# Selective state-space layer with top-2 expert routing, batches software-pipelined

A Trainium2 kernel in raw Bass, and a series of changes to it. Each change is traced through the code, then its result is given.

Eight batches pass through a software pipeline: while batch `w.b` runs its state scan, the epilogue of batch `w.e` (output projection, norm, top-2 experts, store) and the prologue of batch `w.p` (input projection, convolution, step sizes) run between the scan steps. `plan` places the pieces in rows under a cost budget `ROOM`, and `parts` gives each engine its pieces, shifted by the lags in `LAG`, one row per scan quarter; `SEG_FIRST` and `SEG_LAST` have a single row. In each row of the other segments ACT computes `dA`, Pool computes `dbu`, DVE scans them, PE transposes the state into `hTp`, and DVE adds it into `y`; the row's pieces follow or lie between. PE's pieces use three PSUM banks in rotation, handed over with `bank_full` and `bank_taken`. Semaphore counts order all shared buffers, several of which serve more than one piece.

## The inputs

The reference program's inputs, by name, type and shape:

~~~text
L0_attn_hidden_states: float32 [8, 512, 512]
L0_attn_in_proj_w: float32 [2048, 512]
L0_attn_conv_w: float32 [1024, 4]
L0_attn_conv_b: float32 [1024]
L0_attn_x_proj_w: float32 [64, 1024]
L0_attn_dt_proj_w: float32 [1024, 32]
L0_attn_dt_proj_b: float32 [1024]
L0_attn_A_log: float32 [1024, 16]
L0_attn_D: float32 [1024]
L0_attn_out_proj_w: float32 [512, 1024]
L0_ffn_gate_w: float32 [8, 512]
L0_ffn_expert_w: float32 [8, 512, 512]
L0_ffn_expert_b: float32 [8, 512]
~~~

## The kernel

This version passes the check below. Parts that the changes do not touch are left out, as marked.

~~~python
from contextlib import ExitStack
import concourse.bass as bass
from concourse import mybir
ALU = mybir.AluOpType
ACT = mybir.ActivationFunctionType
F32 = mybir.dt.float32
U32 = mybir.dt.uint32
I32 = mybir.dt.int32
AX = mybir.AxisListType
P = 128
NB = 8
L = 512
DM = 512
DI = 2 * DM
NS = 16
RANK = DM // 16
TAPS = 4
NE = 8
TOP = 2
KD = DM // P
ND = DI // P
NT = L // P
KX = RANK + 2 * NS
HALF = DI // DM
EPS = 1e-5
TILES = (TOP * L + NE * (P - 1)) // P
FORI = 3
USES_BANK = ("z", "yT", "out", "x1T", "gate", "count", "rank", "wT", "bias", "xsT", "moe", "x", "xproj", "Ct", "yinit", "dt")
QUARTERS = ND // 2
STEPS = NS * QUARTERS
NH = HALF * NT
BANKS = 3
Z_SLOTS = 4
def each(name, n):
    return [(name, j) for j in range(n)]
def by_half(name):
    return [(name, h, t) for h in range(HALF) for t in range(NT)]
EPI = [("load_res",)] + by_half("out") + by_half("yT") + by_half("z") + [("ln1",), ("ln1x",)] + each("x1T", NT) \
    + [("gate",), ("count",), ("rank",), ("place",)] + each("scatter", NT) + [("load_E",), ("route",), ("wT",)] + each("xsT", TILES) \
    + each("bias", NT) + each("moe", TILES) + each("gather", NT) + each("combine", NT) + [("ln2",), ("ln2x",), ("store",)]
PRO = [("load_hx",)] + each("x", ND) + each("sig", ND) + [("load_hz",)] + each("xproj", 2) + [("Ct",)] + each("skip", ND) + each("yinit", ND) + each("dt", ND)
def needs(x):
    name, k = x[0], x[-1] if len(x) == 2 else 0
    i = x[1] * NT + x[2] if len(x) == 3 else None
    def half(name, i):
        return (name, i // NT, i % NT)
    if name == "z":
        return [(half("yT", i - Z_SLOTS), 0), (half("z", i - 1), 2 if i == NT else 0)]
    if name == "yT":
        return [(half("z", i), 3), (half("out", i - 4), 0)]
    if name == "out":
        return [(half("yT", i), 2), (half("out", i - 1), 2 if i == NT else 0)]
    return {
        "ln1": [(half("out", HALF * NT - 1), 1)], "ln1x": [(("ln1",), 3)], "x1T": [(("ln1x",), 1 + (k > 1))], "gate": [(("x1T", NT - 1), 2)],
        "count": [(("gate",), 3)], "rank": [(("count",), 0)], "place": [(("rank",), 1)], "scatter": [(("place",), 2 + (k == NT - 1))],
        "load_E": [(("place",), 1)], "route": [(("place",), 1)], "wT": [(("route",), 1)],
        "bias": [(("wT",), 2), (("scatter", NT - 1), 3), (("bias", k - 1), 3)] if name == "bias" else [],
        "xsT": [(("scatter", NT - 1), 3), (("xsT", k - 2), 2), (("moe", k - 4), 0)] if name == "xsT" else [],
        "moe": [(("xsT", k), 2), (("moe", k - 2), 2)] if name == "moe" else [],
        "gather": [(("moe", TILES - 1), 3)], "combine": [(("gather", NT - 1), 2 + k // 2)], "ln2": [(("combine", NT - 1), 0)],
        "ln2x": [(("ln2",), 2)], "store": [(("ln2x",), 0)],
        "load_hx": [(half("z", HALF * NT - 1), 0)], "load_hz_e": [(half("z", HALF * NT - 1), 0)],
        "x": [(("load_hx",), 3), (("x", k - 1), 1), (("x", k - 2), 3)] if name == "x" else [],
        "sig": [(("x", k), 3)], "load_hz": [(("x", ND - 1), 0)], "xproj": [(("sig", ND - 1), 4)], "Ct": [(("xproj", 1), 2)],
        "yinit": [(("skip", k), 1)] if name == "yinit" else [],
        "skip": [(("sig", ND - 1), 4) if k < 3 else (("yinit", k - 3), 1)] if name == "skip" else [],
        "dt": [(("xproj", 1), 2), (("yinit", ND - 1), 1), (("dt", k - 1), 1), (("dt", k - 2), 3)] if name == "dt" else [],
    }.get(name, [])
SHARES = {"z": 4, "x": 4, "out": 4, "moe": 4, "xproj": 4}
COST = {"yT": 0.5, "x1T": 0.5, "xsT": 0.5, "yinit": 0.5, "gate": 0.4, "count": 0.1, "rank": 0.2, "Ct": 0.1}
ROOM = 4.4
LAG = {
    "act": {"sig": 0, "skip": 0, "gate": 2, "ln1": 2},
    "dve": {"x": 1, "z": 2, "ln1": 0, "ln1x": 0, "place": 0, "route": 0, "combine": 0, "ln2": 0, "ln2x": 0},
    "pool": {"sig": 2, "scatter": 0, "gather": 0, "dt": 4},
}
DEFAULT_LAG = {"sp": 0, "act": 1, "dve": 1, "pool": 1}
def plan(pieces):
    shares, through, waiting, users, over, at = [], {}, list(pieces), [], 0.0, 0
    def can_start(x):
        if x in users:
            return True
        if x[0] in USES_BANK and len(users) >= BANKS and through.get(users[-BANKS], at) >= at:
            return False
        return all(p not in pieces or (p in through and through[p] + d <= at) for p, d in needs(x))
    while waiting:
        room, row = ROOM + min(over, 0.0), []
        while room > 0:
            x = next((x for x in waiting if can_start(x)), None)
            if x is None:
                break
            waiting.remove(x)
            if x[0] in USES_BANK:
                begun = sum(y == x for r in shares for y, _ in r)
                users += [x] if not begun else []
                for share in range(begun, SHARES.get(x[0], 1)):
                    if room <= 0:
                        waiting.insert(0, x)
                        break
                    row.append((x, share))
                    room -= COST.get(x[0], 1.0)
                else:
                    through[x] = at
            else:
                through[x] = at
        over = room
        shares.append(row)
        at += 1
    return shares, through
class Segment:
    def __init__(self, pieces, blocks, next_blocks, steps=STEPS):
        self.shares, self.through = plan(pieces)
        self.steps = steps
        self.use = {x: k for k, x in enumerate(x for row in self.shares for x, share in row if share == 0)}
        self.blocks = blocks
        self.place = {x: (s, k) for s in range(2) for k, x in enumerate(blocks[s])}
        self.after = {x: (blocks[s] + next_blocks[s:s + 1])[k + 1:k + 2] for x, (s, k) in self.place.items()}
    def parts(self, engine):
        rows = [[] for _ in range(self.steps or 1)]
        if engine == "pe":
            parts = [(at, x) for at, row in enumerate(self.shares) for x in row]
        else:
            parts = sorted(((at + LAG.get(engine, {}).get(x[0], DEFAULT_LAG[engine]), x) for x, at in self.through.items()), key=lambda p: p[0])
        for at, x in parts:
            rows[min(len(rows) - 1, at)].append(x)
        return rows
def slots(*parts):
    return [sum([p[s] for p in parts], []) for s in range(2)]
W_ZO = [[("Wz", 0), ("Wz", 1)], [("Wo", 0), ("Wo", 1)]]
W_X = [[("Wx", 0)], [("Wx", 1)]]
W_E = [[("We", k) for k in range(1, TILES, 2)], [("We", k) for k in range(0, TILES, 2)]]
FIRST_X, FIRST_ZO = [("Wx", 0), ("Wx", 1)], [("Wz", 0), ("Wo", 0)]
FULL = EPI[:EPI.index(("xsT", 0))] + PRO + EPI[EPI.index(("xsT", 0)):]
SEG_FIRST = Segment([x for x in PRO if x != ("load_hz",)], W_X, FIRST_X, 0)
SEG_PRO = Segment(PRO, W_X, FIRST_ZO)
SEG_FULL = Segment(FULL, slots(W_ZO, W_X, W_E), FIRST_ZO)
SEG_EPI = Segment(EPI + [("load_hz_e",)], slots(W_ZO, W_E), FIRST_ZO)
SEG_LAST = Segment(EPI, slots(W_ZO, W_E), [], 0)
PRO_USES, EPI_USES = len(SEG_PRO.use) // BANKS, len(SEG_EPI.use) // BANKS
PRO_W, EPI_W = [len(x) for x in SEG_PRO.blocks], [len(x) for x in SEG_EPI.blocks]
assert len(SEG_PRO.use) == BANKS * PRO_USES and len(SEG_EPI.use) == BANKS * EPI_USES
def block_of(piece):
    name = piece[0]
    if name == "z":
        return ("Wz", piece[1]), piece[2] == NT - 1
    if name == "out":
        return ("Wo", piece[1]), piece[2] == NT - 1
    if name == "moe":
        return ("We", piece[1]), True
    if name == "x":
        return ("Wx", piece[1] // KD), piece[1] % KD == KD - 1
    return None, False
LAST_READER = {block_of(x)[0]: x for x in PRO + EPI if block_of(x)[1]}
class When:
    def __init__(self, seg, b, odd, bank_base, w_base):
        self.seg, self.b, self.odd = seg, b, odd
        self.e, self.p = b - 1, b + 1
        self.bank_base, self.w_base = bank_base, w_base
    def bank(self, piece):
        k = self.seg.use[piece]
        return k % BANKS, self.bank_base + k // BANKS + 1
    def weights(self, block):
        s, k = self.seg.place[block]
        return s, self.w_base[s] + (k + 1)
def periods(engine, period, last):
    def w_base(pros, epis):
        return [pros * PRO_W[s] + epis * EPI_W[s] for s in range(2)]
# ... lines 168 to 177 left out
def build(nc, hid, hidT, w_inT, conv_w, conv_b, w_xT, w_dtT, dt_b, A_log, D, w_outT, gateT, w_expT, exp_b, ident_c, before_c, ramp_c, out):
    with ExitStack() as ctx:
        def sb(name, shape, dt=F32):
            return ctx.enter_context(nc.sbuf_tensor(name, shape, dt))
        def sem(name):
            return ctx.enter_context(nc.semaphore(name))
        def pair(name):
            return [sem(f"{name}{s}") for s in range(2)]
# ... lines 186 to 227 left out
        den = sb("den", [P, NT])
        mix = sb("mix", [P, NT, TOP])
        hit_w = sb("hit_w", [P, NT, TOP, NE])
        wt = sb("wt", [P, NT, NE])
        over = sb("over", [P, NE, NT])
        tiles = sb("tiles", [P, NE])
        end = sb("end", [P, NE])
        begin = sb("begin", [P, NE])
        row = sb("row", [P, NT, NE])
        hit_row = sb("hit_row", [P, NT, TOP, NE])
        place = sb("place", [P, NT, TOP], U32)
        past = sb("past", [1, TILES, NE])
        owner = sb("owner", [1, TILES])
        tile_expert = sb("tile_expert", [1, TILES], I32)
        ysb = [sb("ysb", [P, DM])[:, :], xpre[1][:, TAPS - 1:]]
        third = [side[0][:, :], side[1][:, :], xpre[0][:, TAPS - 1:]]
        zy = [xpre[0][:, TAPS - 1:], xpre[1][:, TAPS - 1:], zs[0][:, :], zs[1][:, :]]
        dA = [ctx.enter_context(nc.psum_tensor(f"dA{s}", [P, L], F32)) for s in range(2)]
        hTp = [ctx.enter_context(nc.psum_tensor(f"hTp{s}", [P, DM], F32)) for s in range(3)]
        bank = [ctx.enter_context(nc.psum_tensor(f"bank{s}", [P, 512], F32)) for s in range(BANKS)]
        b_dram = nc.dram_tensor("b_scratch", (NB, NS, L), F32).ap()
        xs_dram = nc.dram_tensor("sorted_tokens", (TILES * P, DM), F32).ap()
        ys_dram = nc.dram_tensor("sorted_results", (TILES * P, DM), F32).ap()
        const_in = sem("const_in")
        negA_ready = sem("negA_ready")
        pads_ready = sem("pads_ready")
        w_loaded = pair("w_loaded")
        hidT_in = sem("hidT_in")
        res_in = sem("res_in")
        bank_full = [sem(f"bank_full{s}") for s in range(BANKS)]
        bank_taken = [sem(f"bank_taken{s}") for s in range(BANKS)]
# ... lines 259 to 297 left out
        seen, seen_sp, seen_pool = sem("seen"), sem("seen_sp"), sem("seen_pool")
        def tok(t):
            return slice(t * P, (t + 1) * P)
        def block_src(block):
            kind, h = block
            cols = slice(h * DM, (h + 1) * DM)
            if kind == "Wx":
                src = w_inT[:, cols]
            elif kind == "Wz":
                src = w_inT[:, DI + h * DM:DI + (h + 1) * DM]
            elif kind == "Wo":
                src = w_outT[cols, :]
            else:
                src = w_expT[h]
            return src.rearrange("(k p) n -> p k n", p=P)
        NCONST = 12
        def tile_slot(k):
            return k % 2, k // 2 + 1, (TILES + 1 - k % 2) // 2
        def choices(t):
            return tokT[:, t, :], (zs[0][:, :], zs[1][:, :], ysb[0], xpre[0][:, TAPS - 1:])[t]
        blk = ctx.enter_context(nc.Block())
        @blk.sync
        def _(sync):
# ... lines 321 to 331 left out
            sync.wait_ge(pads_ready, 5)
            sync.dma_start(xs_dram.rearrange("(k p) c -> p k c", p=P), ysb[0].unsqueeze(1).broadcast_to((P, TILES, DM))).then_inc(xs_zeroed, 16)
            def load_B(b, n):
                sync.dma_start(Bbc[n % 2][:, :], b_dram[b, n:n + 1, :].broadcast_to((P, L))).then_inc(b_loaded[n % 2], 16)
            def load_expert(w, k):
                sync.sem_inc(seen_sp, 1)
                e = sync.value_load(tile_expert[0:1, k:k + 1], min_val=0, max_val=NE - 1)
                s = w.weights(("We", k))[0]
                sync.dma_start(wslot[s][:, :, :], block_src(("We", e))).then_inc(w_loaded[s], 16)
            def load_tokens(k):
                s = k % 2
                sync.dma_start(zs[s][:, :], xs_dram[k * P:(k + 1) * P, :]).then_inc(xs_in[s], 16)
            def piece(w, x):
# ... lines 345 to 364 left out
                elif name == "store":
                    for t in range(NT):
                        sync.wait_ge(out_ready, w.e * NT + (t + 1))
                        sync.dma_start(out[w.e, tok(t), :], res[:, t, :]).then_inc(out_stored, 16)
                elif name == "load_E":
                    sync.wait_ge(owner_ready, w.e + 1)
# ... lines 371 to 403 left out
            def period(w):
                for step, pieces in enumerate(w.seg.parts("sp")):
                    n, q = step // QUARTERS, step % QUARTERS
                    if w.seg.steps and q == 0:
                        if not (w.seg is SEG_PRO and n == 0):
                            sync.wait_ge(dbu_done, w.b * (NS * ND) + n * ND)
                        if n + 1 < NS:
                            load_B(w.b, n + 1)
                        elif w.seg is not SEG_EPI:
                            load_B(w.p, 0)
                    for x in pieces:
                        piece(w, x)
                if w.seg is SEG_FIRST:
                    sync.wait_ge(b_stored, 16)
                    load_B(w.p, 0)
# ... lines 419 to 421 left out
        def _(pe):
            def accumulate(dst, lhs, rhs, n, share=None):
                for k in range(n) if share is None else range(n * share // 4, n * (share + 1) // 4):
                    mm = nc.tensor.matmul(dst, lhs(k), rhs(k), start=(k == 0), stop=(k == n - 1))
                return mm
            def state_part(G, n, i, first):
                g, t = i // NT, i % NT
                if t == 0:
                    pe.wait_ge(scan_done, G * ND + (g + 1) * KD)
                if not (first and n == 0 and i < 3):
                    pe.wait_ge(acc_done, G * NH + (i - 2 if i >= 3 else (-1, 0, -2)[i]))
                for j in range(KD):
                    mm = nc.tensor.transpose(hTp[i % 3][:, tok(j)], hst[n % 2][:, g * KD + j, tok(t)], ident[:, :])
                mm.then_inc(hT_done, 1)
            def piece(w, x, share):
                name = x[0]
# ... lines 438 to 442 left out
                if block:
                    slot_w, loads = w.weights(block)
                    W = wslot[slot_w]
                    if share == 0:
                        pe.wait_ge(w_loaded[slot_w], loads * 16)
                if name == "x":
                    j = x[1]
                    if j == 0 and share == 0:
                        pe.wait_ge(hidT_in, 16 if w.seg is SEG_FIRST else w.p * 32)
                    mm = accumulate(ps[:, :], lambda k: W[:, k, tok(j % KD)], lambda k: hT[:, k, :], KD, share)
                elif name == "xproj":
                    c = slice(x[1] * (L // 2), (x[1] + 1) * (L // 2))
                    if share == 0:
                        pe.wait_ge(x_ready, w.p * ND + ND)
                    mm = accumulate(ps[0:KX, c], lambda k: w_x[:, k, :], lambda k: u[1 - w.odd][:, k, c], ND, share)
                elif name == "Ct":
                    sx, vx = w.bank(("xproj", 1))
                    pe.wait_ge(bank_taken[sx], vx)
                    for t in range(NT):
                        mm = nc.tensor.matmul(ps[:, t * NS:(t + 1) * NS], xdbl[0:KX, tok(t)], ident[0:KX, RANK + NS:KX], start=True, stop=True)
                elif name == "yinit":
                    j = x[1]
                    pe.wait_ge(xd_ready, w.p * ND + (j + 1))
                    for t in range(NT):
                        mm = nc.tensor.transpose(ps[:, tok(t)], third[j % 3][:, tok(t)], ident[:, :])
                elif name == "dt":
                    j = x[1]
                    mm = nc.tensor.matmul(ps[:, :], w_dt[:, j * P:(j + 1) * P], xdbl[0:RANK, :], start=True, stop=True)
                elif name == "z":
                    t = x[2]
                    if x[1] == 0 and t == 0 and share == 0:
                        pe.wait_ge(hidT_in, 2 * NB * 16 if w.seg is SEG_LAST else w.e * 32 + 48)
                    mm = accumulate(ps[:, :], lambda k: hT[:, k, tok(t)], lambda k: W[:, k, :], KD, share)
                elif name == "yT":
                    h, t = x[1], x[2]
                    pe.wait_ge(yg_done, w.e * (HALF * NT) + (h * NT + t + 1))
                    for k in range(KD):
                        mm = nc.tensor.transpose(ps[:, tok(k)], zy[t][:, tok(k)], ident[:, :])
                elif name == "out":
                    h, t = x[1], x[2]
                    sy, vy = w.bank(("yT", h, t))
                    if share == 0:
                        pe.wait_ge(bank_taken[sy], vy)
                    mm = accumulate(ps[:, :], lambda k: tokT[:, k, tok(t)], lambda k: W[:, k, :], KD, share)
                elif name == "x1T":
# ... lines 488 to 491 left out
                elif name == "gate":
                    for t in (NT - 2, NT - 1):
                        sy, vy = w.bank(("x1T", t))
                        pe.wait_ge(bank_taken[sy], vy)
                    for t in range(NT):
                        mm = accumulate(ps[:, t * NE:(t + 1) * NE], lambda k: tokT[:, k, tok(t)], lambda k: gate[:, k, :], KD)
# ... lines 498 to 501 left out
                elif name == "bias":
                    t = x[1]
                    sy, vy = w.bank(("wT",))
                    pe.wait_ge(bank_taken[sy], vy)
                    mm = nc.tensor.matmul(ps[:, :], wTs[:, tok(t)], expb, start=True, stop=True)
                elif name == "count":
# ... lines 508 to 527 left out
                if share == SHARES.get(name, 1) - 1:
                    mm.then_inc(bank_full[s], 1)
            def period(w):
                first = w.seg is SEG_PRO
                for step, pieces in enumerate(w.seg.parts("pe")):
                    n, q = step // QUARTERS, step % QUARTERS
                    m = n if q == 3 else n - 1
                    parts = (2 * ((q + 1) % QUARTERS), 2 * ((q + 1) % QUARTERS) + 1)
                    if not w.seg.steps or (first and m < 0):
                        parts = ()
                    for i in parts[:1]:
                        state_part(w.b * NS + m, m % NS, i, first)
                    for x, share in pieces:
                        piece(w, x, share)
                    for i in parts[1:]:
                        state_part(w.b * NS + m, m % NS, i, first)
            def last(w):
                for i in range(2, NH):
                    state_part(NB * NS - 1, NS - 1, i, False)
                period(w)
# ... lines 548 to 551 left out
        def _(act):
            nc.scalar.preload_act_table_set("natural_log_exp_and_others")
            act.wait_ge(const_in, 16 * NCONST)
            nc.scalar.activation(negA[:, :, :], negA[:, :, :], ACT.Exp).then_inc(negA_ready, 1)
            act.wait_ge(negA_ready, 2)
            act.wait_ge(pads_ready, 3)
            def rsqrt(w, base):
                act.wait_ge(mv_ready, w.e * (2 * NT) + (base + 1) * NT)
                nc.scalar.activation(lnv[:, :], mv[:, :, 1], ACT.Ln, bias=eps[:, 0:1]).then_inc(lnv_ready, 1)
                act.wait_ge(lnv_ready, w.e * 2 + (base + 1))
                nc.scalar.activation(rstd[:, :], lnv[:, :], ACT.Exp, scale=-0.5).then_inc(rstd_ready, 1)
            def piece(w, x):
                name = x[0]
# ... lines 565 to 568 left out
                if name == "x":
# ... lines 570 to 572 left out
                    nc.scalar.activation(u[1 - w.odd][:, j, :], ps[:, :], ACT.Identity, bias=cb[:, j:j + 1], scale=cw[:, j, TAPS - 1:TAPS])
                    nc.scalar.activation(xpre[j % 2][:, TAPS - 1:], ps[:, :], ACT.Copy).then_inc(bank_taken[s], 1)
                elif name == "sig":
                    j, base = x[1], w.p * (3 * ND) + 3 * x[1]
# ... lines 577 to 579 left out
                    act.wait_ge(conv_done, w.p * ND + (j + 1))
                    nc.scalar.activation(a, u[1 - w.odd][:, j, :], ACT.Exp, scale=-1.0).then_inc(sig_step, 1)
                    act.wait_ge(sig_step, base + 1)
                    nc.scalar.activation(a, a, ACT.Ln, bias=1.0).then_inc(sig_step, 1)
                    act.wait_ge(sig_step, base + 2)
                    nc.scalar.activation(a, a, ACT.Exp, scale=-1.0).then_inc(sig_step, 1)
                elif name == "xproj":
                    c = slice(x[1] * (L // 2), (x[1] + 1) * (L // 2))
                    if not (isinstance(w.p, int) and w.p == 0):
                        act.wait_ge(b_stored, w.p * 16)
                    nc.scalar.activation(xdbl[:, c], ps[0:KX, c], ACT.Copy).then_inc(bank_taken[s], 1)
                elif name == "yinit":
                    j = x[1]
                    if w.seg is SEG_FULL:
                        act.wait_ge(yg_done, w.e * (HALF * NT) + HALF * NT)
                    nc.scalar.activation(y[1 - w.odd][:, :, j * P:(j + 1) * P], ps[:, :].rearrange("p (t d) -> p t d", t=NT),
                                         ACT.Copy).then_inc(bank_taken[s], 1)
                elif name == "skip":
                    j = x[1]
                    act.wait_ge(x_ready, w.p * ND + ND)
                    if j > 2:
                        sy, vy = w.bank(("yinit", j - 3))
                        act.wait_ge(bank_full[sy], vy)
                    nc.scalar.activation(third[j % 3], u[1 - w.odd][:, j, :], ACT.Copy, scale=dskip[:, j:j + 1]).then_inc(xd_ready, 1)
                elif name == "dt":
                    j, a = x[1], third[x[1] % 3]
                    if not (w.seg is SEG_FIRST and j < 3):
                        act.wait_ge(delta_ready, w.p * ND + (j - 2))
                    nc.scalar.activation(a, ps[:, :], ACT.Abs, bias=dtb[:, j:j + 1]).then_inc(sp_step, 1)
                    nc.scalar.activation(delta[1 - w.odd][:, j, :], ps[:, :], ACT.Relu, bias=dtb[:, j:j + 1]).then_inc(bank_taken[s], 1)
                    act.wait_ge(sp_step, w.p * (2 * ND) + (2 * j + 1))
                    nc.scalar.activation(a, a, ACT.Exp, scale=-1.0).then_inc(sp_step, 1)
                    act.wait_ge(sp_step, w.p * (2 * ND) + (2 * j + 2))
                    nc.scalar.activation(a, a, ACT.Ln, bias=1.0).then_inc(sp_ready, 1)
                elif name == "z":
                    i = x[1] * NT + x[2]
                    if i == 0:
                        act.wait_ge(combined, w.e * (TOP * NT) + 1)
                    if i > 1:
                        act.wait_ge(yg_done, w.e * (HALF * NT) + (i - 1))
                    base = w.e * (2 * HALF * NT) + 2 * i
                    a = side[i % 2][:, :]
                    nc.scalar.activation(zy[i % Z_SLOTS], ps[:, :], ACT.Copy)
                    nc.scalar.activation(a, ps[:, :], ACT.Exp, scale=-1.0).then_inc(bank_taken[s], 1)
                    act.wait_ge(bank_taken[s], v)
                    nc.scalar.activation(a, a, ACT.Ln, bias=1.0).then_inc(zsig_step, 1)
                    act.wait_ge(zsig_step, base + 1)
                    nc.scalar.activation(a, a, ACT.Exp, scale=-1.0).then_inc(zsig_step, 1)
                elif name in ("yT", "x1T", "xsT"):
                    t = x[-1] % NT
                    nc.scalar.activation(tokT[:, :, tok(t)], ps[:, :].rearrange("p (k t) -> p k t", k=KD), ACT.Copy).then_inc(bank_taken[s], 1)
                elif name == "ln1":
                    rsqrt(w, 0)
                elif name == "ln2":
                    rsqrt(w, 1)
                elif name == "gate":
                    act.wait_ge(gap_ready, w.e + 1)
                    nc.scalar.activation(eg[:, :], gap[:, :], ACT.Exp).then_inc(eg_ready, 1)
                elif name == "moe":
                    slot, come, tiles_in = tile_slot(x[1])
                    if come > 1:
                        act.wait_ge(ys_stored[slot], w.e * (16 * tiles_in) + 16 * (come - 1))
                    nc.scalar.activation(ysb[slot], ps[:, :], ACT.Copy).then_inc(bank_taken[s], 1)
                elif name == "wT":
                    nc.scalar.activation(wTs, ps[0:NE, :], ACT.Copy).then_inc(bank_taken[s], 1)
            def period(w):
                for step, pieces in enumerate(w.seg.parts("act")):
                    n, q = step // QUARTERS, step % QUARTERS
                    if w.seg.steps:
                        for j in (2 * q, 2 * q + 1):
                            if n == 0:
                                act.wait_ge(u_ready, w.b * ND + (j + 1))
                            if not (w.seg is SEG_PRO and n == 0 and j < 2):
                                act.wait_ge(scan_done, w.b * (NS * ND) + (n * ND + j - 1))
                            nc.scalar.activation(dA[j % 2][:, :], delta[w.odd][:, j, :], ACT.Exp, scale=negA[:, j, n:n + 1]).then_inc(exp_done, 1)
                    for x in pieces:
                        piece(w, x)
            periods(act, period, period)
        @blk.gpsimd
        def _(pool):
            def piece(w, x):
                if x[0] == "scatter":
# ... lines 662 to 665 left out
                    for c in range(TOP):
                        nc.gpsimd.indirect_dma_start(xs_dram[:, :], bass.IndirectOffsetOnAxis(ap=place[:, t, c:c + 1], axis=0),
                                                     res[:, t, :], None).then_inc(scattered, 16)
                elif x[0] == "gather":
                    t = x[1]
                    if t == 0:
                        for k in range(2):
                            slot, _, tiles_in = tile_slot(k)
                            pool.wait_ge(ys_stored[slot], w.e * (16 * tiles_in) + 16 * tiles_in)
                            pool.sem_inc(seen_pool, 1)
                    for c in range(TOP):
                        nc.gpsimd.indirect_dma_start(choices(t)[c], None, ys_dram[:, :],
                                                     bass.IndirectOffsetOnAxis(ap=place[:, t, c:c + 1], axis=0)).then_inc(gathered, 16)
                elif x[0] == "sig":
                    j, x_j = x[1], u[1 - w.odd][:, x[1], :]
                    pool.wait_ge(sig_step, w.p * (3 * ND) + 3 * (j + 1))
                    nc.gpsimd.tensor_tensor(x_j, x_j, side[j % 2][:, :], ALU.mult).then_inc(x_ready, 1)
                elif x[0] == "dt":
                    delta_of(w, x[1])
            def delta_of(w, j):
                d, x_j = delta[1 - w.odd][:, j, :], u[1 - w.odd][:, j, :]
                pool.wait_ge(sp_ready, w.p * ND + (j + 1))
                nc.gpsimd.tensor_tensor(d, d, third[j % 3], ALU.add).then_inc(delta_ready, 1)
                pool.wait_ge(delta_ready, w.p * ND + (j + 1))
                nc.gpsimd.tensor_tensor(x_j, d, x_j, ALU.mult).then_inc(u_ready, 1)
            def period(w):
                for step, pieces in enumerate(w.seg.parts("pool")):
                    n, q = step // QUARTERS, step % QUARTERS
                    if w.seg.steps:
                        if q == 0:
                            pool.wait_ge(b_loaded[n % 2], w.b * (16 * NS // 2) + 16 * (n // 2 + 1))
                        for j in (2 * q, 2 * q + 1):
                            if n == 0:
                                pool.wait_ge(u_ready, w.b * ND + (j + 1))
                            if not (w.seg is SEG_PRO and n == 0 and j < 4):
                                pool.wait_ge(scan_done, w.b * (NS * ND) + (n * ND + j - 3))
                            nc.gpsimd.tensor_tensor(dbu[j % 4][:, :], u[w.odd][:, j, :], Bbc[n % 2][:, :], ALU.mult).then_inc(dbu_done, 1)
                    for x in pieces:
                        piece(w, x)
# ... lines 705 to 707 left out
        def _(dve):
            for s in range(2):
                nc.vector.memset(xpre[s][:, 0:TAPS - 1], 0.0).then_inc(pads_ready, 1)
            dve.sem_inc(combined, 1)
            nc.vector.memset(eps[:, :], EPS).then_inc(pads_ready, 1)
            nc.vector.memset(ysb[0], 0.0).then_inc(pads_ready, 1)
            nc.vector.memset(ones[:, :], 1.0).then_inc(pads_ready, 1)
            dve.wait_ge(negA_ready, 1)
            nc.vector.tensor_scalar(negA[:, :, :], negA[:, :, :], -1.0, None, ALU.mult).then_inc(negA_ready, 1)
            def state_part(G, n, i, odd, first):
                g, t = i // NT, i % NT
                y_part = y[odd][:, t, g * DM:(g + 1) * DM]
                dve.wait_ge(hT_done, G * NH + (i + 1))
                if not (first and n == 0):
                    dve.wait_ge(acc_done, G * NH + (i + 1 - NH))
                nc.vector.scalar_tensor_tensor(y_part, hTp[i % 3][:, :], Ct[odd][:, t, n:n + 1], y_part, ALU.mult, ALU.add).then_inc(acc_done, 1)
            ROUTE_STEPS = 2 * NT + 12
            def norm(w, base, t):
                dve.wait_ge(rstd_ready, w.e * 2 + (base + 1))
                return nc.vector.tensor_scalar(res[:, t, :], res[:, t, :], mv[:, t, 0:1], rstd[:, t:t + 1], ALU.subtract, ALU.mult)
            def stats(w, base, t):
                nc.vector.bn_stats(st[:, t, :], res[:, t, :]).then_inc(st_done, 1)
            def aggregate(w, base):
                for t in range(NT):
                    dve.wait_ge(st_done, w.e * (2 * NT) + (base * NT + t + 1))
                    dve.sem_inc(seen, 1)
                    nc.vector.bn_aggr(mv[:, t, :], st[:, t, :]).then_inc(mv_ready, 1)
            def piece(w, x):
# ... lines 736 to 740 left out
                if name == "x":
# ... lines 742 to 744 left out
                    for k in range(TAPS - 1):
# ... lines 746 to 748 left out
                        tap = nc.vector.scalar_tensor_tensor(x_j, xpre[j % 2][:, k:k + L], cw[:, j, k:k + 1], x_j, ALU.mult, ALU.add)
                        tap.then_inc(conv_done if k == TAPS - 2 else tap_done, 1)
                elif name == "Ct":
                    nc.vector.tensor_copy(Ct[1 - w.odd][:, :, :], ps[:, 0:NT * NS].rearrange("p (t n) -> p t n", t=NT)).then_inc(bank_taken[s], 1)
                elif name == "z":
                    h, t = x[1], x[2]
# ... lines 755 to 757 left out
                    dve.wait_ge(acc_done, w.e * (NS * NH) + ((NS - 1) * NH + h * NT + t + 1))
                    nc.vector.tensor_tensor(zy[t], zy[t], y[1 - w.odd][:, t, h * DM:(h + 1) * DM], ALU.mult).then_inc(zy_done, 1)
                    dve.wait_ge(zy_done, i + 1)
                    dve.wait_ge(zsig_step, i * 2 + 2)
                    nc.vector.tensor_tensor(zy[t], zy[t], side[t % 2][:, :], ALU.mult).then_inc(yg_done, 1)
                elif name == "out":
                    h, t = x[1], x[2]
                    if h == 0 and t == 0:
                        dve.wait_ge(res_in, w.e * 16 + 16)
                    if h:
                        so, vo = w.bank(("out", 0, t))
                        dve.wait_ge(bank_taken[so], vo)
                    nc.vector.tensor_tensor(res[:, t, :], ps[:, :], res[:, t, :], ALU.add).then_inc(bank_taken[s], 1)
                    if h:
                        dve.wait_ge(bank_taken[s], v)
# ... lines 773 to 778 left out
                elif name == "gate":
# ... lines 780 to 795 left out
                    dve.wait_ge(route_step, base + (2 * NT + 2))
                    nc.vector.tensor_tensor(hits[:, :, :], hit[:, :, 0, :], hit[:, :, 1, :], ALU.add).then_inc(hits_ready, 1)
                elif name == "place":
                    base = w.e * ROUTE_STEPS + (2 * NT + 2)
# ... lines 800 to 803 left out
                    dve.wait_ge(bank_taken[sc], vc)
                    nc.vector.tensor_reduce(tiles[:, :], over[:, :, :], AX.X, ALU.add).then_inc(route_step, 1)
                    dve.wait_ge(route_step, base + 1)
                    nc.vector.tensor_tensor_scan(end[:, :], ones[:, 0:NE], tiles[:, :], 0.0, ALU.mult, ALU.add).then_inc(route_step, 1)
                    dve.wait_ge(route_step, base + 2)
                    nc.vector.tensor_tensor(begin[:, :], end[:, :], tiles[:, :], ALU.subtract).then_inc(route_step, 1)
                    nc.vector.tensor_tensor(past[:, :, :], ramp[0:1, 0:TILES].unsqueeze(2).broadcast_to((1, TILES, NE)),
                                            end[0:1, :].unsqueeze(1).broadcast_to((1, TILES, NE)), ALU.is_ge).then_inc(route_step, 1)
                    sr, vr = w.bank(("rank",))
                    dve.wait_ge(bank_full[sr], vr)
                    dve.wait_ge(route_step, base + 3)
                    nc.vector.scalar_tensor_tensor(row[:, :, :], begin[:, :].unsqueeze(1).broadcast_to((P, NT, NE)), float(P),
                                                   bank[sr][:, 0:NT * NE].rearrange("p (t e) -> p t e", t=NT), ALU.mult, ALU.add).then_inc(bank_taken[sr], 1)
                    dve.wait_ge(route_step, base + 4)
                    nc.vector.tensor_reduce(owner[:, :], past[:, :, :], AX.X, ALU.add).then_inc(route_step, 1)
# ... lines 819 to 860 left out
            def period(w):
                first = w.seg is SEG_PRO
                for step, pieces in enumerate(w.seg.parts("dve")):
                    n, q = step // QUARTERS, step % QUARTERS
                    done = n * NH + 2 * q - (NH - 1)
                    def add_part(k):
                        if w.seg.steps and not (first and k < 0):
                            state_part(w.b * NS + k // NH, k // NH % NS, k % NH, w.odd if k >= 0 else 1 - w.odd, first)
                    add_part(done)
                    for j in (2 * q, 2 * q + 1) if w.seg.steps else ():
                        tile = n * ND + j + 1
                        dve.wait_ge(exp_done, w.b * (NS * ND) + tile)
                        dve.wait_ge(dbu_done, w.b * (NS * ND) + tile)
                        if not (first and n < 2):
                            dve.wait_ge(hT_done, w.b * (NS * NH) + ((n - 2) * NH + (j // KD + 1) * NT))
                        nc.vector.tensor_tensor_scan(hst[n % 2][:, j, :], dA[j % 2][:, :], dbu[j % 4][:, :], 0.0, ALU.mult, ALU.add).then_inc(scan_done, 1)
                    add_part(done + 1)
                    for x in pieces:
                        piece(w, x)
            def last(w):
                for i in range(1, NH):
                    state_part(NB * NS - 1, NS - 1, i, 1, False)
                period(w)
            periods(dve, period, last)
def kernel(**inputs):
# ... lines 886 to 888 left out
    def arr(name):
        return np.asarray(inputs[name])
    hid = arr("L0_attn_hidden_states")
    arrays = {
# ... lines 893 to 908 left out
        "ramp_c": np.tile(np.concatenate([np.arange(2 * NE), P * np.arange(NT)]).astype(np.float32), (P, 1)),
# ... lines 910 to 912 left out
    args = [nc.dram_tensor(f"in_{k}", v.shape, mybir.dt.from_np(v.dtype), kind="ExternalInput").ap() for k, v in arrays.items()]
    out = nc.dram_tensor("out", hid.shape, F32, kind="ExternalOutput").ap()
# ... lines 915 to 918 left out
~~~

## The check

Each version is built for the chip and then run in the instruction-level simulator with its race detector on. The run must end, and the outputs must be finite and agree with the reference within bounds. A version can fail by a data race (a PSUM bank conflict among them), a semaphore race, a deadlock, NaN or inf, wrong values, a read of memory that it has not written, or a refusal by the build. The simulator fills memory that was never written with NaN and refuses most reads of bytes that still belong to an earlier tile.

## Change 1, to the kernel above

~~~diff
--- before.py
+++ after.py
@@ -57,21 +57,21 @@
         "bias": [(("wT",), 2), (("scatter", NT - 1), 3), (("bias", k - 1), 3)] if name == "bias" else [],
         "xsT": [(("scatter", NT - 1), 3), (("xsT", k - 2), 2), (("moe", k - 4), 0)] if name == "xsT" else [],
         "moe": [(("xsT", k), 2), (("moe", k - 2), 2)] if name == "moe" else [],
-        "gather": [(("moe", TILES - 1), 3)], "combine": [(("gather", NT - 1), 2 + k // 2)], "ln2": [(("combine", NT - 1), 0)],
+        "gather": [(("moe", TILES - 1), 4)], "combine": [(("gather", NT - 1), 3 + k // 2)], "ln2": [(("combine", NT - 1), 0)],
         "ln2x": [(("ln2",), 2)], "store": [(("ln2x",), 0)],
         "load_hx": [(half("z", HALF * NT - 1), 0)], "load_hz_e": [(half("z", HALF * NT - 1), 0)],
         "x": [(("load_hx",), 3), (("x", k - 1), 1), (("x", k - 2), 3)] if name == "x" else [],
-        "sig": [(("x", k), 3)], "load_hz": [(("x", ND - 1), 0)], "xproj": [(("sig", ND - 1), 4)], "Ct": [(("xproj", 1), 2)],
-        "yinit": [(("skip", k), 1)] if name == "yinit" else [],
-        "skip": [(("sig", ND - 1), 4) if k < 3 else (("yinit", k - 3), 1)] if name == "skip" else [],
+        "sig": [(("x", k), 4)], "load_hz": [(("x", ND - 1), 0)], "xproj": [(("sig", ND - 1), 4)], "Ct": [(("xproj", 1), 2)],
+        "yinit": [(("skip", k), 2)] if name == "yinit" else [],
+        "skip": [(("sig", ND - 2 + k), 5) if k < 2 else (("yinit", k - 2), 1)] if name == "skip" else [],
         "dt": [(("xproj", 1), 2), (("yinit", ND - 1), 1), (("dt", k - 1), 1), (("dt", k - 2), 3)] if name == "dt" else [],
     }.get(name, [])
 SHARES = {"z": 4, "x": 4, "out": 4, "moe": 4, "xproj": 4}
 COST = {"yT": 0.5, "x1T": 0.5, "xsT": 0.5, "yinit": 0.5, "gate": 0.4, "count": 0.1, "rank": 0.2, "Ct": 0.1}
-ROOM = 4.4
+ROOM = 4.8
 LAG = {
     "act": {"sig": 0, "skip": 0, "gate": 2, "ln1": 2},
-    "dve": {"x": 1, "z": 2, "ln1": 0, "ln1x": 0, "place": 0, "route": 0, "combine": 0, "ln2": 0, "ln2x": 0},
+    "dve": {"x": 2, "z": 2, "ln1": 0, "ln1x": 0, "place": 0, "route": 0, "combine": 0, "ln2": 0, "ln2x": 0},
     "pool": {"sig": 2, "scatter": 0, "gather": 0, "dt": 4},
 }
 DEFAULT_LAG = {"sp": 0, "act": 1, "dve": 1, "pool": 1}
@@ -130,7 +130,8 @@
 W_X = [[("Wx", 0)], [("Wx", 1)]]
 W_E = [[("We", k) for k in range(1, TILES, 2)], [("We", k) for k in range(0, TILES, 2)]]
 FIRST_X, FIRST_ZO = [("Wx", 0), ("Wx", 1)], [("Wz", 0), ("Wo", 0)]
-FULL = EPI[:EPI.index(("xsT", 0))] + PRO + EPI[EPI.index(("xsT", 0)):]
+LATE = each("skip", ND) + each("yinit", ND) + each("dt", ND)
+FULL = EPI[:EPI.index(("xsT", 0))] + PRO[:PRO.index(LATE[0])] + EPI[EPI.index(("xsT", 0)):] + LATE
 SEG_FIRST = Segment([x for x in PRO if x != ("load_hz",)], W_X, FIRST_X, 0)
 SEG_PRO = Segment(PRO, W_X, FIRST_ZO)
 SEG_FULL = Segment(FULL, slots(W_ZO, W_X, W_E), FIRST_ZO)
@@ -240,7 +241,6 @@
         owner = sb("owner", [1, TILES])
         tile_expert = sb("tile_expert", [1, TILES], I32)
         ysb = [sb("ysb", [P, DM])[:, :], xpre[1][:, TAPS - 1:]]
-        third = [side[0][:, :], side[1][:, :], xpre[0][:, TAPS - 1:]]
         zy = [xpre[0][:, TAPS - 1:], xpre[1][:, TAPS - 1:], zs[0][:, :], zs[1][:, :]]
         dA = [ctx.enter_context(nc.psum_tensor(f"dA{s}", [P, L], F32)) for s in range(2)]
         hTp = [ctx.enter_context(nc.psum_tensor(f"hTp{s}", [P, DM], F32)) for s in range(3)]
@@ -464,7 +464,7 @@
                     j = x[1]
                     pe.wait_ge(xd_ready, w.p * ND + (j + 1))
                     for t in range(NT):
-                        mm = nc.tensor.transpose(ps[:, tok(t)], third[j % 3][:, tok(t)], ident[:, :])
+                        mm = nc.tensor.transpose(ps[:, tok(t)], side[j % 2][:, tok(t)], ident[:, :])
                 elif name == "dt":
                     j = x[1]
                     mm = nc.tensor.matmul(ps[:, :], w_dt[:, j * P:(j + 1) * P], xdbl[0:RANK, :], start=True, stop=True)
@@ -597,20 +597,20 @@
                 elif name == "skip":
                     j = x[1]
                     act.wait_ge(x_ready, w.p * ND + ND)
-                    if j > 2:
-                        sy, vy = w.bank(("yinit", j - 3))
+                    if j > 1:
+                        sy, vy = w.bank(("yinit", j - 2))
                         act.wait_ge(bank_full[sy], vy)
-                    nc.scalar.activation(third[j % 3], u[1 - w.odd][:, j, :], ACT.Copy, scale=dskip[:, j:j + 1]).then_inc(xd_ready, 1)
+                    nc.scalar.activation(side[j % 2][:, :], u[1 - w.odd][:, j, :], ACT.Copy, scale=dskip[:, j:j + 1]).then_inc(xd_ready, 1)
                 elif name == "dt":
-                    j, a = x[1], third[x[1] % 3]
-                    if not (w.seg is SEG_FIRST and j < 3):
-                        act.wait_ge(delta_ready, w.p * ND + (j - 2))
-                    nc.scalar.activation(a, ps[:, :], ACT.Abs, bias=dtb[:, j:j + 1]).then_inc(sp_step, 1)
+                    j, a = x[1], side[x[1] % 2]
+                    if not (isinstance(w.p, int) and w.p == 0 and j < 2):
+                        act.wait_ge(delta_ready, w.p * ND + (j - 1))
+                    nc.scalar.activation(a[:, :], ps[:, :], ACT.Abs, bias=dtb[:, j:j + 1]).then_inc(sp_step, 1)
                     nc.scalar.activation(delta[1 - w.odd][:, j, :], ps[:, :], ACT.Relu, bias=dtb[:, j:j + 1]).then_inc(bank_taken[s], 1)
                     act.wait_ge(sp_step, w.p * (2 * ND) + (2 * j + 1))
-                    nc.scalar.activation(a, a, ACT.Exp, scale=-1.0).then_inc(sp_step, 1)
+                    nc.scalar.activation(a[:, :], a[:, :], ACT.Exp, scale=-1.0).then_inc(sp_step, 1)
                     act.wait_ge(sp_step, w.p * (2 * ND) + (2 * j + 2))
-                    nc.scalar.activation(a, a, ACT.Ln, bias=1.0).then_inc(sp_ready, 1)
+                    nc.scalar.activation(a[:, :], a[:, :], ACT.Ln, bias=1.0).then_inc(sp_ready, 1)
                 elif name == "z":
                     i = x[1] * NT + x[2]
                     if i == 0:
@@ -685,7 +685,7 @@
             def delta_of(w, j):
                 d, x_j = delta[1 - w.odd][:, j, :], u[1 - w.odd][:, j, :]
                 pool.wait_ge(sp_ready, w.p * ND + (j + 1))
-                nc.gpsimd.tensor_tensor(d, d, third[j % 3], ALU.add).then_inc(delta_ready, 1)
+                nc.gpsimd.tensor_tensor(d, d, side[j % 2][:, :], ALU.add).then_inc(delta_ready, 1)
                 pool.wait_ge(delta_ready, w.p * ND + (j + 1))
                 nc.gpsimd.tensor_tensor(x_j, d, x_j, ALU.mult).then_inc(u_ready, 1)
             def period(w):
~~~

The change reschedules the prologue tail behind the expert pieces, adjusts several delays, lags and ROOM, and replaces the three `third` buffers with the two `side` buffers. Two things are to be checked: whether every `side[j % 2]` write by `skip` or `dt` follows the last read of its previous contents, and whether ACT issues `sig` for `ND - 1` before `skip` waits on `x_ready`.

Before the first `skip`, Pool reads `side` in `nc.gpsimd.tensor_tensor(x_j, x_j, side[j % 2][:, :], ALU.mult)`, which raises `x_ready`. Every `skip` waits for `w.p * ND + ND`, so all eight products are finished. From j = 2 on, `skip` also waits for `bank_full` of `("yinit", j - 2)`, raised by the last transpose of the same buffer. `dt` from j = 2 on waits for `delta_ready` at `w.p * ND + (j - 1)`, which counts Pool's addition for j - 2. For `dt` 0 and 1 the last readers are `yinit` 6 and 7. `needs` places the `dt` matmuls behind `("yinit", ND - 1)`, and the Trainium skill ("TensorE: Matmul & The Clock Gate") says matmuls complete in program order, so a bank filled for `dt` comes after both reads. Every write follows its last read.

`sig` and `skip` both have lag 0 on ACT. In `SEG_FULL`, `x` 6 and 7 end in rows 25 and 27, `sig` 6 and 7 fall in rows 29 and 31, and `skip` 0 in row 34. In `SEG_PRO` the last three rows are 16, 17 and 22, and `SEG_FIRST` sorts its single row by the same numbers. ACT issues the eighth `sig` first.

Verdict: it passes the check.

Result: the version passed the check.

## Change 2, to the kernel above

~~~diff
--- before.py
+++ after.py
@@ -51,8 +51,8 @@
     if name == "out":
         return [(half("yT", i), 2), (half("out", i - 1), 2 if i == NT else 0)]
     return {
-        "ln1": [(half("out", HALF * NT - 1), 1)], "ln1x": [(("ln1",), 3)], "x1T": [(("ln1x",), 1 + (k > 1))], "gate": [(("x1T", NT - 1), 2)],
-        "count": [(("gate",), 3)], "rank": [(("count",), 0)], "place": [(("rank",), 1)], "scatter": [(("place",), 2 + (k == NT - 1))],
+        "ln1": [(half("out", HALF * NT - 1), 1)], "ln1x": [(("ln1",), 2)], "x1T": [(("ln1x",), 1)], "gate": [(("x1T", NT - 1), 2)],
+        "count": [(("gate",), 2)], "rank": [(("count",), 0)], "place": [(("rank",), 1)], "scatter": [(("place",), 2 + (k == NT - 1))],
         "load_E": [(("place",), 1)], "route": [(("place",), 1)], "wT": [(("route",), 1)],
         "bias": [(("wT",), 2), (("scatter", NT - 1), 3), (("bias", k - 1), 3)] if name == "bias" else [],
         "xsT": [(("scatter", NT - 1), 3), (("xsT", k - 2), 2), (("moe", k - 4), 0)] if name == "xsT" else [],
@@ -68,7 +68,7 @@
     }.get(name, [])
 SHARES = {"z": 4, "x": 4, "out": 4, "moe": 4, "xproj": 4}
 COST = {"yT": 0.5, "x1T": 0.5, "xsT": 0.5, "yinit": 0.5, "gate": 0.4, "count": 0.1, "rank": 0.2, "Ct": 0.1}
-ROOM = 4.4
+ROOM = 4.9
 LAG = {
     "act": {"sig": 0, "skip": 0, "gate": 2, "ln1": 2},
     "dve": {"x": 1, "z": 2, "ln1": 0, "ln1x": 0, "place": 0, "route": 0, "combine": 0, "ln2": 0, "ln2x": 0},
~~~

The change shortens the planned delays before `ln1x`, the later `x1T` pieces and `count`, and raises ROOM to 4.9. Two things are to be checked: whether DVE's `gate` can finish `hits` without work PE issues after `count`, and whether DVE's `ln1x` can get `rstd_ready` from ACT's `rsqrt` when both fall in the same row.

Let `gate` be planned in row g. `LAG` puts it in row g + 1 on DVE and g + 2 on ACT, and PE takes `count` in g + 2 at the earliest; in `SEG_FULL` these are rows 24, 25, 26 and 26. ACT's row g + 2 starts with exponentials that wait for DVE's scans of row g + 1, and DVE issues those scans ahead of that row's pieces. `parts` sorts stably, so `gate` comes first among ACT's pieces there; it waits for `gap_ready` from the DVE piece already running and raises `eg_ready`. DVE's row g + 1 needs nothing from PE later than the first state part of row g + 1. `hits_ready` is reached without anything PE issues after `count`.

`ln1` is planned in row 18, where DVE runs it. ACT runs it in row 20, and DVE's `ln1x` is in row 20 too. ACT issues its row-20 exponentials before its pieces, so DVE's scans can proceed. `rsqrt` waits for `mv_ready` at 8 · `w.e` + 4, raised in row 18, and for its own `lnv_ready`. `rstd_ready` needs nothing from `ln1x`. `SEG_LAST` keeps this order in its one row.

Verdict: it passes the check.

Result: the version passed the check.

## Change 3, to the kernel above

~~~diff
--- before.py
+++ after.py
@@ -57,18 +57,18 @@
         "bias": [(("wT",), 2), (("scatter", NT - 1), 3), (("bias", k - 1), 3)] if name == "bias" else [],
         "xsT": [(("scatter", NT - 1), 3), (("xsT", k - 2), 2), (("moe", k - 4), 0)] if name == "xsT" else [],
         "moe": [(("xsT", k), 2), (("moe", k - 2), 2)] if name == "moe" else [],
-        "gather": [(("moe", TILES - 1), 3)], "combine": [(("gather", NT - 1), 2 + k // 2)], "ln2": [(("combine", NT - 1), 0)],
+        "gather": [(("moe", TILES - 1), 4)], "combine": [(("gather", NT - 1), 3)], "ln2": [(("combine", NT - 1), 0)],
         "ln2x": [(("ln2",), 2)], "store": [(("ln2x",), 0)],
         "load_hx": [(half("z", HALF * NT - 1), 0)], "load_hz_e": [(half("z", HALF * NT - 1), 0)],
-        "x": [(("load_hx",), 3), (("x", k - 1), 1), (("x", k - 2), 3)] if name == "x" else [],
-        "sig": [(("x", k), 3)], "load_hz": [(("x", ND - 1), 0)], "xproj": [(("sig", ND - 1), 4)], "Ct": [(("xproj", 1), 2)],
+        "x": [(("load_hx",), 2), (("x", k - 1), 1), (("x", k - 2), 3)] if name == "x" else [],
+        "sig": [(("x", k), 4)], "load_hz": [(("x", ND - 1), 0)], "xproj": [(("sig", ND - 1), 3)], "Ct": [(("xproj", 1), 2)],
         "yinit": [(("skip", k), 1)] if name == "yinit" else [],
-        "skip": [(("sig", ND - 1), 4) if k < 3 else (("yinit", k - 3), 1)] if name == "skip" else [],
+        "skip": [(("sig", ND - 2 + k), 3) if k < 2 else (("yinit", k - 2), 1)] if name == "skip" else [],
         "dt": [(("xproj", 1), 2), (("yinit", ND - 1), 1), (("dt", k - 1), 1), (("dt", k - 2), 3)] if name == "dt" else [],
     }.get(name, [])
 SHARES = {"z": 4, "x": 4, "out": 4, "moe": 4, "xproj": 4}
 COST = {"yT": 0.5, "x1T": 0.5, "xsT": 0.5, "yinit": 0.5, "gate": 0.4, "count": 0.1, "rank": 0.2, "Ct": 0.1}
-ROOM = 4.4
+ROOM = 4.9
 LAG = {
     "act": {"sig": 0, "skip": 0, "gate": 2, "ln1": 2},
     "dve": {"x": 1, "z": 2, "ln1": 0, "ln1x": 0, "place": 0, "route": 0, "combine": 0, "ln2": 0, "ln2x": 0},
~~~

The change retunes delays around `gather`, `combine`, `x`, `sig`, `xproj` and `skip`, starts `skip` from individual `sig` and `yinit` pieces, and raises ROOM to 4.9. Two things are to be checked: whether ACT issues `sig` for `ND - 1` before the first `skip` waits on `x_ready`, and whether uses of `xpre[0]` through `third` stay apart from its use in `choices`.

`sig` and `skip` both have lag 0 on ACT, and `skip` 0 is planned at least three rows after `sig` 6. In `SEG_PRO` `x` 6 and 7 end in rows 11 and 12, so `sig` 6 and 7 fall in rows 15 and 16 and `skip` 0 in row 18. In `SEG_FULL` the pairs are rows 24 and 25, then 28 and 29, with `skip` 0 in row 31. `SEG_FIRST` sorts its one row by the `SEG_PRO` numbers. ACT has issued all eight `sig` pieces when `skip` 0 waits for `w.p * ND + ND`.

`third[2]` is `xpre[0]`, used by `skip` and `dt` for j = 2 and 5; `choices(3)` names the same bytes as a `gather` target. In `SEG_FULL` `dt` 5 is planned in row 48, so Pool's last read of `third[2]` is in row 52. `moe` 6 ends in row 46 and each `moe` needs `("moe", k - 2)` two rows before, so `moe` 14 is not before row 54 and `gather` not before 58. Pool issues both, and `delta_of` waits for `delta_ready` after its addition, so the read is complete. In the next period ACT's first `z` waits for `combined` before any later `skip`. The uses stay apart.

Verdict: it passes the check.

Result: the version passed the check.

## Change 4, to the kernel above

~~~diff
--- before.py
+++ after.py
@@ -68,7 +68,7 @@
     }.get(name, [])
 SHARES = {"z": 4, "x": 4, "out": 4, "moe": 4, "xproj": 4}
 COST = {"yT": 0.5, "x1T": 0.5, "xsT": 0.5, "yinit": 0.5, "gate": 0.4, "count": 0.1, "rank": 0.2, "Ct": 0.1}
-ROOM = 4.4
+ROOM = 3.9
 LAG = {
     "act": {"sig": 0, "skip": 0, "gate": 2, "ln1": 2},
     "dve": {"x": 1, "z": 2, "ln1": 0, "ln1x": 0, "place": 0, "route": 0, "combine": 0, "ln2": 0, "ln2x": 0},
@@ -464,7 +464,7 @@
                     j = x[1]
                     pe.wait_ge(xd_ready, w.p * ND + (j + 1))
                     for t in range(NT):
-                        mm = nc.tensor.transpose(ps[:, tok(t)], third[j % 3][:, tok(t)], ident[:, :])
+                        mm = nc.tensor.transpose(ps[:, tok(t)], side[j % 2][:, tok(t)], ident[:, :])
                 elif name == "dt":
                     j = x[1]
                     mm = nc.tensor.matmul(ps[:, :], w_dt[:, j * P:(j + 1) * P], xdbl[0:RANK, :], start=True, stop=True)
~~~

The change lowers ROOM to 3.9 and switches the source of the `yinit` transposes on PE from `third[j % 3]` to `side[j % 2]`. Two things are to be checked: whether pieces that `parts` clamps into the last row still run in an order their waits allow, and whether `skip` and `yinit` address the same buffer for every `j`.

`parts` sorts ACT's, DVE's and Pool's pieces by planned row plus lag, stably, and only then applies `rows[min(len(rows) - 1, at)].append(x)`. Clamped pieces keep their order, and PE's follow the order of `shares`. In a last row with scan steps, DVE's `add_part` calls need state parts from PE's row before and from the head of that row, not the one PE issues after its pieces. The clamp leaves an order the waits allow.

`skip` fills `third[j % 3]` while `yinit` reads `side[j % 2]`; they differ for j = 2 to 5. In `SEG_FIRST` at ROOM 3.9, row 23 takes `Ct`, `yinit` 0 and `yinit` 1; `can_start` holds `yinit` 2 back, because `Ct`, three uses before it, ends in that row. Row 24 then takes `skip` 3, `skip` 4 and `yinit` 2. `skip` 3 writes `third[0]`, which is `side[0]`, after waiting for `bank_full` of `("yinit", 0)`. `yinit` 2 reads `side[0]` after waiting for three `xd_ready` counts. Nothing orders that write against that read, so the two race.

`yinit` 2 also takes `skip` 0's product instead of the one in `xpre[0]`; such wrong values would show only in the final comparison.

Verdict: it fails with a data race.

Result: the version failed with a data race.

~~~text
RaceCondition: Single-core race (core 0)
WRITE(side0) without proper synchronization with prior op READ(side0) which is PE instruction #61, but this WRITE is only synchronized with PE instructions through #60.
Prior Instruction I-1992 :  PE Matmult wait:S[xd_ready]>=3 out=[dt.float32@bank1_set:[[512, 128], [1, 128]]] in=[dt.float32@ident_set:[[128, 128], [1, 128]], dt.float32@side0_set:[[512, 128], [1, 128]]] start_tensor_calc=True stop_tensor_calc=True is_transpose=True tile_size=(128, 128) tile_position=(0, 0) 
Current Instruction I-8092 : ACT Activation wait:S[bank_full2]>=4 out=[dt.float32@side0_set:[[512, 128], [1, 512]]] in=[dt.float32@u0_set+1536:[[4096, 128], [1, 512]], 0, dt.float32@dskip_set+3:[[8, 128], [1, 1]], 0] func=ActivationFunctionType.Copy  update:S[xd_ready]++1
~~~
